# A change to a kernel

A Trainium2 kernel in raw Bass. Each change is traced through the code before it is run; then its result is given, and at the end why.

## The inputs

The reference program's inputs, by name, type and shape:

~~~text
x: float32 [4, 512, 256]
ctx_1024: float32 [4, 512, 256]
L0_ffn_kernel: bfloat16 [256, 256]
L0_ffn_input_scale: float32 [1]
L0_ffn_kernel_scale: float32 [1]
L0_ffn_bias: bfloat16 [256]
L1_xattn_Wq: float32 [256, 256]
L1_xattn_Wkv: float32 [512, 256]
L1_xattn_Wproj: float32 [256, 256]
L1_xattn_bproj: float32 [256]
L1_ffn_router_weight: float32 [8, 256]
L1_ffn_router_bias: float32 [8]
L1_ffn_gate_up_proj: float32 [8, 1024, 256]
L1_ffn_gate_up_proj_bias: float32 [8, 1024]
L1_ffn_down_proj: float32 [8, 256, 512]
L1_ffn_down_proj_bias: float32 [8, 256]
~~~

## The kernel

This version passes the check below. Parts that the changes do not touch are left out, as marked.

~~~python
from contextlib import ExitStack
import concourse.bass as bass
import numpy as np
from concourse import mybir
F32, F16, BF16, I32 = mybir.dt.float32, mybir.dt.float16, mybir.dt.bfloat16, mybir.dt.int32
ALU, ACT, AX = mybir.AluOpType, mybir.ActivationFunctionType, mybir.AxisListType
P = 128
B, S, D = 4, 512, 256
H, HD = 16, 16
T = S // P
KD = D // P
NT = B * T
E, I = 8, 512
# ... lines 14 to 30 left out
def tables():
    pos = np.arange(S, dtype=np.float64)
    base = (np.arange(0, HD, 2) + 0.4 * HD) / (1.4 * HD)
    scale = base[None, :] ** (pos / 512.0)[:, None]
# ... lines 35 to 39 left out
    for name, s, decay in (("q", scale, gamma[None, :] ** within[:, None]),
                           ("k", 1.0 / scale, gamma[None, :] ** -within[:, None])):
        cos = np.repeat(np.cos(angle) * s, 2, axis=-1)
        sin = np.repeat(np.sin(angle) * s, 2, axis=-1) * np.tile(sign, HD // 2)
# ... lines 44 to 57 left out
    out["before"] = np.tile((np.arange(E)[None, :] < np.arange(E)[:, None]).astype(np.float32)[None], (P, 1, 1))
    return out
def xattn_ffn_moe_kernel(nc, t, out):
    dram = lambda name, shape, dt: nc.dram_tensor(name, shape, dt, kind="Internal").ap()
# ... lines 62 to 64 left out
    x_d = dram("x_d", (NT, P, D), F32)
    xt_d = dram("xt_d", (2, B, P, KD, S), F16)
    with ExitStack() as both:
# ... lines 68 to 71 left out
        phase_a(nc, t, stack0_d, stack1_d, max_d, x_d, xt_d, load_w, raw)
        phase_m(nc, t, out, x_d, xt_d, raw, raw_b, w_in, load_w)
# ... lines 74 to 79 left out
def phase_a(nc, t, stack0_d, stack1_d, max_d, x_d, xt_d, load_w, raw):
    with ExitStack() as ctx:
        def sb(name, shape, dt=F32):
            return ctx.enter_context(nc.sbuf_tensor(name, shape, dt))
        def sem(name):
            return ctx.enter_context(nc.semaphore(name))
# ... lines 86 to 138 left out
        const_in = sem("const_in")
# ... lines 140 to 214 left out
        def banks_free(planned):
            order, done = [], set()
            filled = {"misc": [None, None], "sc": [None, None]}
            def emit(step):
# ... lines 219 to 228 left out
                done.add(step)
# ... lines 230 to 244 left out
        def _(sp):
            n_const = [0]
            def const(dst, src):
                sp.dma_start(dst, src).then_inc(const_in, 16)
# ... lines 249 to 332 left out
            def next_x(b, _):
                sp.wait_ge(ffn_x, (b + 1) * 2)
                sp.dma_start(x_d.rearrange("(b t) p d -> b p t d", b=B)[b], x_p[:]).then_inc(x_mid, 16)
# ... lines 336 to 343 left out
            def x_back_(b, _):
# ... lines 345 to 348 left out
                sp.dma_start(x_a[:], x_d.rearrange("(b t) p d -> b p t d", b=B)[b]).then_inc(x_back, 16)
            def out_store(b, _):
                sp.wait_ge(pr_x, (b + 1) * 2)
                sp.dma_start(x_d.rearrange("(b t) p d -> b p t d", b=B)[b], x_a[:]).then_inc(x_out, 16)
# ... lines 353 to 359 left out
        def _(pool):
# ... lines 361 to 369 left out
            def rotate_k(b, _):
# ... lines 371 to 380 left out
                for i in range(T):
                    ins = pool.tensor_tensor(k_r[:, i], k_r[:, i], ctx_s[:, i], ALU.add)
# ... lines 383 to 483 left out
        def _(dve):
# ... lines 485 to 491 left out
            def to_e4m3(v, m, dst, done):
                done(dve.tensor_scalar(m.bitcast(I32), v.bitcast(I32), 0x7F800000, None, ALU.bitwise_and))
                done(dve.tensor_scalar(m, m, 2.0 ** -6, 1.5 * 2.0 ** 20, ALU.max, ALU.mult))
                done(dve.tensor_tensor(v, v, m, ALU.add))
                done(dve.tensor_tensor(v, v, m, ALU.subtract))
                done(dve.tensor_scalar(m, v, 1.1 * 2.0 ** 119, 0.0, ALU.mult, ALU.mult))
                return dve.tensor_tensor(dst, v, m, ALU.add)
# ... lines 499 to 501 left out
            def quantise_weights(b, _):
# ... lines 503 to 505 left out
                dve.wait_ge(const_in, N_CONST * 16)
# ... lines 507 to 513 left out
            def variance(x, bn6_, mv_, ve_, nm_, s_bn, s_mv, s_ve, n):
# ... lines 515 to 522 left out
                dve.tensor_scalar(ve_[:], mv_[:, :, 1], EPS, None, ALU.add).then_inc(s_ve, 1)
# ... lines 524 to 543 left out
            def rotate(b, _):
# ... lines 545 to 555 left out
                dve.tensor_tensor(q_r[:], q_r[:], q_s[:], ALU.add).then_inc(rot_q, 1)
# ... lines 557 to 561 left out
            def state_sum(b, half):
# ... lines 563 to 568 left out
                for c in range(1, T - 1):
                    dve.wait_ge(state_ok, n + 2 * c - 1)
                    dve.tensor_tensor(state[:, c], u[:, c], state[:, c - 1], ALU.add).then_inc(state_ok, 1)
# ... lines 572 to 585 left out
            def r_add_(b, arg):
# ... lines 587 to 589 left out
                dve.tensor_tensor(xs, bank("r_outs", arg)[:, 0:P], xs, ALU.add).then_inc(r_add, 1)
            def quantise(b, i):
# ... lines 592 to 597 left out
                if i == 0:
# ... lines 599 to 601 left out
                    done(dve.tensor_scalar(m.bitcast(I32), v.bitcast(I32), 0x7F800000, None, ALU.bitwise_and))
                    done(dve.tensor_scalar(m, m, 2.0 ** -6, 1.5 * 2.0 ** 20, ALU.max, ALU.mult))
                if i == 1:
                    done(dve.tensor_tensor(v, v, m, ALU.add))
                    done(dve.tensor_tensor(v, v, m, ALU.subtract))
                if i == 2:
                    done(dve.tensor_scalar(m, v, 1.1 * 2.0 ** 119, 0.0, ALU.mult, ALU.mult))
                    need(dve, xq_tr, b * 2)
                    done(dve.tensor_tensor(flat(x_q[:]), v, m, ALU.add))
# ... lines 611 to 615 left out
            def linear_add(b, u):
# ... lines 617 to 619 left out
                dve.tensor_tensor(y_b[:], y_a[:], bias0[:, None, :].to_broadcast([P, 2, D]),
                                  ALU.add).then_inc(ffn_b, 1)
                dve.wait_ge(ffn_b, n)
                xs = x_p[:, 2 * u:2 * u + 2, :]
                dve.tensor_tensor(xs, xs, y_b[:], ALU.add).then_inc(ffn_x, 1)
# ... lines 625 to 656 left out
            def x_bias_(b, _):
                dve.wait_ge(x_back, (b + 1) * 16)
                dve.tensor_tensor(x_a[:], x_a[:], biasp[:, None, :].to_broadcast([P, T, D]), ALU.add).then_inc(x_bias, 1)
            def o_add(b, u):
# ... lines 661 to 663 left out
                dve.tensor_tensor(xs, bank("o_proj", u), xs, ALU.add).then_inc(pr_x, 1)
# ... lines 665 to 830 left out
                pe.wait_ge(o_take, b * QUADS + q + 1)
                for qt in range(T):
                    ins = pe.matmul(to[:, 4 * qt:4 * qt + 4], o_raw[:, q % 2, qt * P:(qt + 1) * P], pick[:],
                                    start=True, stop=True)
                ins.then_inc(den_mm, 1)
            def den_turn_(b, q):
                to = take("den_turn", q, (o_norm, b * QUADS + q + 1))
                pe.wait_ge(den_spread, b * QUADS + q + 1)
                for qt in range(T):
                    ins = pe.transpose(to[:, qt * P:(qt + 1) * P], rden_rows[:, qt * P:(qt + 1) * P], ident[:])
                ins.then_inc(den_turn, 1)
            def o_proj(b, u):
                to = take("o_proj", u, (pr_x, b * 2 + u + 1))
                pe.wait_ge(o_norm, (b + 1) * QUADS)
                for i in range(2):
                    tok = slice((2 * u + i) * P, (2 * u + i + 1) * P)
                    for q in range(QUADS):
                        ins = pe.matmul(to[:, i * D:(i + 1) * D], o_t[:, q, tok], wp[:, q, :],
                                        start=(q == 0), stop=(q == QUADS - 1))
                ins.then_inc(pr_mm, 1)
            def turn4(b, k):
                to = take("turn4", k, (t4_lo, b * 2 + k + 1))
                pe.wait_ge(la_out, b + 1)
                turn(to, x_an, k).then_inc(tr4, 1)
            run({"quantise_weights": quantise_weights,
                 "turn0": turn0, "state": state_, "r_scores": r_scores, "r_outs": r_outs,
                 "turn_q": turn_q, "linear": linear, "turn3": turn3, "qk": qk, "v": v, "maxima": maxima,
                 "max_turn": max_turn, "score": score, "values": values, "den": den, "den_turn": den_turn_,
                 "o_proj": o_proj, "turn4": turn4})
TURN0 = ((0, 1), (1, 1), (0, 0), (1, 0))
N_CONST = 7
CONSTS = 4
W8_STEPS = 8
QUANT_STEPS = 7
def phase_m(nc, t, out, x_d, xt_d, raw, raw_b, w_in, load_w):
    with ExitStack() as ctx:
        def sb(name, shape, dt=F32):
            return ctx.enter_context(nc.sbuf_tensor(name, shape, dt))
        def sem(name):
            return ctx.enter_context(nc.semaphore(name))
        N = B * S
        CH = N // 512
        U = CH * IT
        GU, DN = KD * 2 * I, IT * D
        WSTEP = 1024
        WP = (GU + DN) // WSTEP
        LAG = 2
        PE_LAG = 3
        x_all = sb("x_all", [P, NT, D])
        xt = [sb(f"xt{i}", [P, B, KD, S], F16) for i in range(2)]
        ident, before = sb("ident_m", [P, P]), sb("before", [P, E, E])
        wr_raw = sb("wr_raw", [P, KD, E])
        wr = [sb(f"wr{i}", [P, KD, E], F16) for i in range(2)]
        bias_r, bias_d = sb("bias_r", [P, E]), sb("bias_d", [E, D])
        logit = sb("logit", [P, NT, E])
        above, equal = sb("above", [P, NT, E * E]), sb("equal", [P, NT, E * E])
        rank, top, expo = sb("rank", [P, NT, E]), sb("top", [P, NT]), sb("expo", [P, NT, E])
        total, combine = sb("total", [P, NT]), sb("combine", [P, NT, E])
        scaled = sb("scaled", [P, E, NT])
        combine_t = sb("combine_t", [E, N])
        w = [[sb(f"w_{e}{i}", [P, GU + DN], F16) for i in range(2)] for e in range(2)]
        bias16, share = sb("bias16", [P, 2, 8]), sb("share", [P, 2, NT])
        gate, up = sb("gate", [P, 2, 512]), sb("up", [P, 2, 512])
        glu, prod = sb("glu", [P, 2, 512]), sb("prod", [P, 2, 512])
        h16 = [sb(f"h16_{i}", [P, 4, 512], F16) for i in range(2)]
        gu_ps = ctx.enter_context(nc.psum_tensor("gu_ps", [P, 4, 512], F32))
        dn_ps = ctx.enter_context(nc.psum_tensor("dn_ps", [P, 4, 512], F32))
        const_in = sem("m_const_in")
        x_in = [sem(f"m_x_in{b}") for b in range(B)]
        wr_in = sem("wr_in")
        wr_hi, wr_lo = sem("wr_hi"), sem("wr_lo")
        rt_mm = sem("rt_mm")
        rt = sem("rt")
        rt_exp = sem("rt_exp")
        ct_tr, ct_cp = sem("ct_tr"), sem("ct_cp")
        bd_mm, bd_x = sem("bd_mm"), sem("bd_x")
        w_hi, w_lo = sem("w_hi"), sem("w_lo")
        w_bias, w_share = sem("w_bias"), sem("w_share")
        gate_mm, up_mm = sem("gate_mm"), sem("up_mm")
        gate_ok, glu_ok, up_ok, prod_ok = sem("gate_ok"), sem("glu_ok"), sem("up_ok"), sem("prod_ok")
# ... lines 911 to 916 stand in the diff
                for k in range(2):
                    run_expert(k, k, False)
                if loop:
                    with engine.Fori(1, E // 2 - 1) as i:
                        for k in range(2):
                            run_expert(2 * i + k, k, False)
                else:
                    for e in range(2, E - 2):
                        run_expert(e, e % 2, False)
                for k in range(2):
                    run_expert(E - 2 + k, k, k == 1)
            return emit
        block = ctx.enter_context(nc.Block())
        @block.sync
        def _(sp):
            sp.dma_start(wr_raw[:], t["wr_t"].rearrange("(k p) e -> p k e", k=KD)).then_inc(wr_in, 16)
            for b in range(B):
                for hl in range(2):
                    sp.dma_start(xt[hl][:, b], xt_d[hl, b]).then_inc(x_in[b], 16)
            sp.dma_start(ident[:], t["ident"]).then_inc(const_in, 16)
            sp.dma_start(before[:], t["before"]).then_inc(const_in, 16)
            sp.dma_start(bias_r[:], t["L1_ffn_router_bias"][None, :].to_broadcast([P, E])).then_inc(const_in, 16)
            sp.dma_start(bias_d[:], t["L1_ffn_down_proj_bias"]).then_inc(const_in, 16)
            sp.dma_start(x_all[:], x_d.rearrange("t p d -> p t d")).then_inc(const_in, 16)
            def after(e):
                sp.wait_ge(w_lo, (e + 1) * WP)
                sp.wait_ge(w_bias, (e + 1) * 2)
            def expert(e, k, last):
                if not last:
                    after(e)
                    load_w(sp, e + 1)
            moe(expert)(sp, loop=False)
            for c in range(CH):
                sp.wait_ge(dn_x, (E - 1) * NT + 4 * c + 4)
                sp.dma_start(out.rearrange("(c t p) d -> c p t d", c=CH, t=4)[c],
                             x_all[:, 4 * c:4 * c + 4, :]).then_inc(y_out, 16)
            sp.wait_ge(y_out, CH * 16)
        def pieces():
            return [slice(i * WSTEP, (i + 1) * WSTEP) for i in range(WP)]
        @block.scalar
        def _(act):
            def split(e, k, i):
                if i == 0:
                    act.wait_ge(w_in, (e + 1) * 3 * 16)
                    need(act, dn_mm, (e - 1) * U)
                act.activation(w[k][0][:, pieces()[i]], raw[:, pieces()[i]], ACT.Copy, scale=WS).then_inc(w_hi, 1)
            def unit(e, k, u):
                n = e * U + u
                act.wait_ge(gate_ok, n + 1)
                need(act, prod_ok, n - 1)
                act.activation(glu[:, u % 2, :], gate[:, u % 2, :], ACT.Gelu_apprx_sigmoid,
                               scale=1 / WS).then_inc(glu_ok, 1)
                act.wait_ge(prod_ok, n + 1)
                need(act, dn_mm, n - 3)
                act.activation(h16[0][:, u % 4, :], prod[:, u % 2, :], ACT.Copy).then_inc(h_hi, 1)
            for i in range(WP):
                split(0, 0, i)
            act.wait_ge(wr_in, 16)
            act.activation(wr[0][:], wr_raw[:], ACT.Copy, scale=WS).then_inc(wr_hi, 1)
            for u in range(LAG):
                unit(0, 0, u)
            act.wait_ge(rt, RT_SUB)
            act.activation(expo[:], expo[:], ACT.Exp).then_inc(rt_exp, 1)
            def expert(e, k, last):
                for u in range(U):
                    if not last and u in SPLIT_AT:
                        split(e + 1, 1 - k, SPLIT_AT.index(u))
                    if u + LAG < U:
                        unit(e, k, u + LAG)
                    elif not last:
                        unit(e + 1, 1 - k, u + LAG - U)
            moe(expert)(act)
        @block.gpsimd
        def _(pool):
            def unit(e, k, u):
                n = e * U + u
# ... lines 993 to 1000 stand in the diff
                        unit(e, k, u + LAG)
                    elif not last:
                        unit(e + 1, 1 - k, u + LAG - U)
            moe(expert)(pool)
        @block.vector
        def _(dve):
            count = [0]
            def done(ins):
                count[0] += 1
                ins.then_inc(rt, 1)
                dve.wait_ge(rt, count[0])
            def split(e, k, i):
                dve.wait_ge(w_hi, e * WP + i + 1)
                dve.scalar_tensor_tensor(w[k][1][:, pieces()[i]], raw[:, pieces()[i]], WS, w[k][0][:, pieces()[i]],
                                         ALU.mult, ALU.subtract).then_inc(w_lo, 1)
                if i == 0:
                    need(dve, up_ok, (e - 1) * U)
                    dve.tensor_scalar(bias16[:, k, 0:4], raw_b[:, 0, 0:4], WS, None, ALU.mult).then_inc(w_bias, 1)
                    dve.tensor_scalar(bias16[:, k, 4:8], raw_b[:, 0, 4:8], WS, WS, ALU.mult, ALU.add).then_inc(w_bias, 1)
                    if not (isinstance(e, int) and e == 0):
                        take_share(e, k)
            def take_share(e, k):
                dve.tensor_copy(share[:, k:k + 1, :], scaled[:, bass.ds(e, 1), :]).then_inc(w_share, 1)
            def unit(e, k, u):
                n = e * U + u
                it = u % IT
                dve.wait_ge(gate_mm, n + 1)
                if u == 0:
                    dve.wait_ge(w_bias, (e + 1) * 2)
                need(dve, glu_ok, n - 1)
                dve.tensor_scalar(gate[:, u % 2, :], gu_ps[:, 2 * (u % 2), :], bias16[:, k, it:it + 1], WS * LIMIT,
                                  ALU.add, ALU.min).then_inc(gate_ok, 1)
                dve.wait_ge(up_mm, n + 1)
                dve.tensor_scalar(up[:, u % 2, :], gu_ps[:, 2 * (u % 2) + 1, :], bias16[:, k, 4 + it:5 + it],
                                  WS * (LIMIT + 1), ALU.add, ALU.min).then_inc(up_ok, 1)
                dve.wait_ge(up_ok, n + 1)
                dve.wait_ge(glu_ok, n + 1)
                need(dve, h_hi, n - 1)
                need(dve, h_lo, n - 1)
                dve.scalar_tensor_tensor(prod[:, u % 2, :], up[:, u % 2, :], WS * (1 - LIMIT), glu[:, u % 2, :],
                                         ALU.max, ALU.mult).then_inc(prod_ok, 1)
            def collect(e, k, c):
                dve.wait_ge(dn_mm, e * U + IT * (c + 1))
                if c == 0:
                    dve.wait_ge(w_share, e + 1)
                    need(dve, dn_x, e * NT)
                for i in range(4):
                    tile = 4 * c + i
                    xs = x_all[:, tile, :]
                    dve.scalar_tensor_tensor(xs, dn_ps[:, 2 * (c % 2) + i // 2, (i % 2) * D:(i % 2 + 1) * D],
                                             share[:, k, tile:tile + 1], xs, ALU.mult, ALU.add).then_inc(dn_x, 1)
            for i in range(WP):
                split(0, 0, i)
            dve.wait_ge(wr_hi, 1)
            dve.scalar_tensor_tensor(wr[1][:], wr_raw[:], WS, wr[0][:], ALU.mult, ALU.subtract).then_inc(wr_lo, 1)
            for u in range(LAG):
                unit(0, 0, u)
            dve.wait_ge(const_in, N_CONST_M * 16)
            dve.wait_ge(rt_mm, 1)
            flat = lambda a: a[:].rearrange("p t e -> p (t e)")
            per_expert = lambda a: a[:].to_broadcast([P, NT, E])
            done(dve.tensor_scalar(flat(logit), dn_ps[:, 0, 0:NT * E], 1 / WS, None, ALU.mult))
            done(dve.tensor_tensor(logit[:], logit[:], bias_r[:, None, :].to_broadcast([P, NT, E]), ALU.add))
            square = lambda a: a[:].rearrange("p t (i j) -> p t i j", i=E)
            this, other = logit[:, :, :, None].to_broadcast([P, NT, E, E]), logit[:, :, None, :].to_broadcast([P, NT, E, E])
            dve.tensor_tensor(square(above), other, this, ALU.is_gt)
            done(dve.tensor_tensor(square(equal), other, this, ALU.is_equal))
            done(dve.tensor_tensor(equal[:], equal[:], before[:].rearrange("p i j -> p (i j)")[:, None, :]
                                   .to_broadcast([P, NT, E * E]), ALU.mult))
            done(dve.tensor_tensor(above[:], above[:], equal[:], ALU.add))
            done(dve.tensor_reduce(rank[:], square(above), AX.X, ALU.add))
            dve.tensor_scalar(rank[:], rank[:], TOPK - 0.5, None, ALU.is_lt)
            done(dve.tensor_reduce(top[:], logit[:], AX.X, ALU.max))
            done(dve.tensor_tensor(expo[:], logit[:], top[:, :, None].to_broadcast([P, NT, E]), ALU.subtract))
            assert count[0] == RT_SUB
            dve.wait_ge(rt_exp, 1)
            done(dve.tensor_tensor(expo[:], expo[:], rank[:], ALU.mult))
            done(dve.tensor_reduce(total[:], expo[:], AX.X, ALU.add))
            done(dve.reciprocal(total[:], total[:]))
            done(dve.tensor_tensor(combine[:], expo[:], total[:, :, None].to_broadcast([P, NT, E]), ALU.mult))
            done(dve.tensor_scalar(scaled[:].rearrange("p e t -> p t e"), combine[:], 1 / (WS * WS), None, ALU.mult))
            assert count[0] == RT_STEPS
            for c in range(4):
                dve.wait_ge(ct_tr, c + 1)
                dve.tensor_copy(combine_t[:, c * 512:(c + 1) * 512], dn_ps[0:E, c, :]).then_inc(ct_cp, 1)
            for u in range(NT // 2):
                dve.wait_ge(bd_mm, u + 1)
                xs = x_all[:, 2 * u:2 * u + 2, :].rearrange("p t d -> p (t d)")
                dve.tensor_tensor(xs, dn_ps[:, u % 4, :], xs, ALU.add).then_inc(bd_x, 1)
            dve.wait_ge(bd_x, NT // 2)
            take_share(0, 0)
            def expert(e, k, last):
                for u in range(U):
                    if not last and u in SPLIT_AT:
                        split(e + 1, 1 - k, SPLIT_AT.index(u))
                    if u + LAG < U:
                        unit(e, k, u + LAG)
                    elif not last:
                        unit(e + 1, 1 - k, u + LAG - U)
                    if u % IT == IT - 1:
                        collect(e, k, u // IT)
            moe(expert)(dve)
        @block.tensor
        def _(pe):
            THREE = ((0, 0), (0, 1), (1, 0))
            def gate_up(e, k, u):
                n = e * U + u
                c, it = u // IT, u % IT
                if u == 0:
                    pe.wait_ge(w_lo, (e + 1) * WP)
                for g, (mm, ok) in enumerate(((gate_mm, gate_ok), (up_mm, up_ok))):
                    need(pe, ok, n - 1)
                    for j, (wi, xi) in enumerate(THREE):
                        for kd in range(KD):
                            col = kd * 2 * I + g * I + it * P
                            ins = pe.matmul(gu_ps[:, 2 * (u % 2) + g, :], w[k][wi][:, col:col + P], xt[xi][:, c, kd, :],
                                            start=(j == 0 and kd == 0), stop=(j == 2 and kd == KD - 1))
                    ins.then_inc(mm, 1)
            def down(e, k, u):
                c, it = u // IT, u % IT
                pe.wait_ge(h_lo, e * U + u + 1)
                if it == 0:
                    need(pe, dn_x, e * NT + 4 * (c - 1))
                    if isinstance(e, int) and e == 0 or c == 0:
                        pe.wait_ge(bd_x, NT // 2)
                for i in range(4):
                    for j, (hi, wi) in enumerate(THREE):
                        ins = pe.matmul(dn_ps[:, 2 * (c % 2) + i // 2, (i % 2) * D:(i % 2 + 1) * D],
                                        h16[hi][:, u % 4, i * P:(i + 1) * P],
                                        w[k][wi][:, GU + it * D:GU + (it + 1) * D],
                                        start=(it == 0 and j == 0 and i % 2 == 0), stop=(it == IT - 1 and j == 2),
# ... lines 1132 to 1137 stand in the diff
                pe.wait_ge(x_in[b], 2 * 16)
            pe.wait_ge(wr_lo, 1)
            for tile in range(NT):
                b, tok = tile // T, slice((tile % T) * P, (tile % T + 1) * P)
                for j, (xi, wi) in enumerate(THREE):
                    for k in range(KD):
                        ins = pe.matmul(dn_ps[:, 0, tile * E:(tile + 1) * E], xt[xi][:, b, k, tok], wr[wi][:, k, :],
                                        start=(j == 0 and k == 0), stop=(j == 2 and k == KD - 1))
            ins.then_inc(rt_mm, 1)
            for u in range(LAG, PE_LAG):
                gate_up(0, 0, u)
            pe.wait_ge(rt, RT_STEPS)
            for c in range(4):
                for i in range(4):
                    ins = pe.transpose(dn_ps[0:E, c, i * P:(i + 1) * P], combine[:, 4 * c + i, :], ident[:])
                ins.then_inc(ct_tr, 1)
            for u in range(NT // 2):
                if u < 4:
                    pe.wait_ge(ct_cp, 4)
                else:
                    pe.wait_ge(bd_x, u - 3)
                for i in range(2):
                    tile = 2 * u + i
                    ins = pe.matmul(dn_ps[:, u % 4, i * D:(i + 1) * D], combine_t[:, tile * P:(tile + 1) * P], bias_d[:],
                                    start=True, stop=True)
                ins.then_inc(bd_mm, 1)
            def expert(e, k, last):
                for u in range(U):
                    if u + PE_LAG < U:
                        gate_up(e, k, u + PE_LAG)
                    elif not last:
                        gate_up(e + 1, 1 - k, u + PE_LAG - U)
                    down(e, k, u)
            moe(expert)(pe)
RT_SUB, RT_STEPS = 8, 13
SPLIT_AT = [3, 6, 9]
ORDER = {
     "rotate_k": ((5,), (35,), (175,), (438,)),
     "split_ctx": ((0,), (106,), (277,), (570,)),
     "split_ctx_low": ((1,), (110,), (282,), (575,)),
     "stats": ((2, 108, 132), (150, 280, 359), (393, 573, 673), (718, 894, 988)),
     "root": ((3, 113, 133), (151, 289, 363), (398, 579, 680), (726, 895, 993)),
     "normalise": ((4, 118, 134), (153, 298, 367), (403, 581, 684), (733, 898, 999)),
     "rotate": ((6,), (156,), (410,), (740,)),
     "turn0": ((8, 12, 23, 30), (103, 107, 162, 171), (274, 286, 418, 432), (567, 583, 746, 760)),
     "turn0_high": ((9, 16, 27, 33), (109, 111, 165, 176), (284, 292, 422, 439), (577, 587, 750, 766)),
     "turn0_low": ((11, 19, 29, 34), (112, 114, 168, 182), (291, 304, 427, 443), (580, 591, 755, 770)),
     "turn0_store": ((14, 21, 31, 36), (115, 117, 170, 186), (296, 307, 429, 448), (582, 593, 757, 775)),
     "stack0": ((40, 64), (184, 212), (442, 495), (769, 825)),
     "state": ((7, 15), (46, 81), (191, 232), (462, 534)),
     "state_sum": ((10, 17), (47, 90), (193, 236), (465, 539)),
     "state_low": ((13, 20), (83, 104), (230, 275), (517, 568)),
     "r_scores": ((48, 50, 56, 61, 74, 79, 85, 91), (198, 200, 204, 209, 229, 237, 246, 252), (466, 474, 483, 491,
        516, 526, 532, 540), (794, 802, 809, 821, 846, 853, 858, 866)),
     "r_mask": ((49, 52, 60, 65, 76, 82, 89, 94), (199, 202, 207, 213, 234, 242, 249, 257), (469, 479, 489, 496, 521,
        530, 535, 542), (798, 807, 812, 826, 851, 855, 862, 869)),
     "r_high": ((51, 55, 67, 70, 78, 86, 92, 97), (201, 205, 210, 217, 238, 247, 253, 261), (476, 484, 492, 502, 525,
        531, 541, 553), (801, 813, 822, 832, 852, 859, 867, 873)),
     "r_low": ((54, 58, 69, 72, 84, 87, 93, 100), (203, 206, 215, 224, 241, 250, 256, 266), (481, 488, 499, 507, 528,
        537, 544, 558), (805, 819, 829, 838, 857, 864, 871, 880)),
     "r_outs": ((63, 66, 73, 77, 88, 95, 99, 102), (208, 214, 222, 228, 248, 258, 264, 273), (490, 497, 508, 512, 538,
        549, 555, 565), (811, 827, 834, 854, 863, 870, 879, 886)),
     "r_add": ((68, 71, 75, 80, 96, 98, 101, 105), (211, 218, 226, 231, 251, 262, 268, 276), (493, 501, 511, 518, 547,
        554, 561, 569), (816, 833, 840, 860, 868, 874, 884, 890)),
     "quantise": ((119, 120, 121), (313, 317, 324), (592, 595, 617), (906, 907, 927)),
     "turn_q": ((122, 123), (331, 333), (624, 645), (934, 955)),
     "copy_q": ((124, 125), (334, 340), (630, 650), (940, 960)),
     "linear": ((126, 127), (342, 345), (653, 659), (963, 969)),
     "linear_scale": ((128, 130), (346, 350), (657, 666), (967, 976)),
     "linear_add": ((129, 131), (348, 355), (662, 668), (972, 979)),
     "turn3": ((135, 137), (375, 378), (689, 695), (1005, 1008)),
     "turn3_take": ((138, 139), (379, 381), (694, 699), (1007, 1013)),
     "qk": ((32, 37, 140, 141), (145, 167, 384, 387), (396, 425, 703, 716), (741, 753, 1015, 1024)),
     "qk_high": ((38, 41, 143, 147), (155, 172, 388, 392), (408, 431, 708, 721), (743, 759, 1019, 1030)),
     "qk_low": ((39, 44, 144, 148), (163, 177, 390, 401), (420, 434, 713, 736), (748, 762, 1021, 1041)),
     "qk_store": ((43, 45, 146, 149), (179, 181, 394, 406), (523, 524, 717, 739), (847, 848, 1025, 1046)),
     "v": ((22, 26), (53, 59), (520, 529), (842, 850)),
     "v_take": ((24, 28), (57, 62), (527, 536), (849, 856)),
     "stack1": ((154, 157, 158, 159), (400, 404, 453, 514), (724, 727, 780, 836), (1034, 1035, 1071, 1117)),
     "next_ctx": ((18,), (116,), (290,), (1315,)),
# ... lines 1218 to 1303 left out
~~~

## The check

Each version is built for the chip and then run in the instruction-level simulator with its race detector on. The run must end, and the outputs must be finite and agree with the reference within bounds. A version can fail by a data race, a semaphore race, a deadlock, NaN or inf, wrong values, a read of memory that it has not written, or a refusal by the build. The simulator fills memory that was never written with NaN and refuses most reads of bytes that still belong to an earlier tile. The race detector takes semaphore waits and drains, with what follows from them, as order. Queue order serves between TensorE's matmuls and transposes, except in the row-tile case below; on another engine it does not order a compute instruction's write after an earlier compute instruction's read, whatever the distance. It also counts as data races, when nothing orders them, two engines on one PSUM bank and 32-partition quadrant, reads included; two matmuls from different row tiles of one tiling mode into one bank and quadrant; and two Pool instructions in which different Q7 cores both read or both write the same 16 partitions, the cores being counted from each operand's start partition. A wait on an engine's compute instruction covers its earlier compute instructions. Most reads of SBUF or PSUM bytes last written under another tensor's name are refused, padding included.

## Change 1, to the kernel above

~~~diff
--- before.py
+++ after.py
@@ -911,6 +911,8 @@
         h_hi, h_lo = sem("h_hi"), sem("h_lo")
         dn_mm, dn_x = sem("dn_mm"), sem("dn_x")
         y_out = sem("y_out")
+        tsem, tg, tg2, tw = sem("tsem"), sem("tg"), sem("tg2"), sem("tw")
+        idx, gx = sb("idx", [P, 1], I32), sb("gx", [P, D])
         N_CONST_M = 5
         def moe(run_expert):
             def emit(engine, loop=True):
@@ -993,8 +995,16 @@
                 pool.wait_ge(h_hi, n + 1)
                 pool.tensor_tensor(h16[1][:, u % 4, :], prod[:, u % 2, :], h16[0][:, u % 4, :],
                                    ALU.subtract).then_inc(h_lo, 1)
+            pool.iota(idx[:], pattern=[[0, 1]], base=0, channel_multiplier=1).then_inc(tsem, 1)
             for u in range(LAG):
                 unit(0, 0, u)
+            pool.wait_ge(tsem, 1)
+            pool.indirect_dma_start(out=gx[:], out_offset=None, in_=x_d.rearrange("t p d -> (t p) d"),
+                in_offset=bass.IndirectOffsetOnAxis(ap=idx[:, 0:1], axis=0), bounds_check=N - 1, oob_is_err=False).then_inc(tg, 16)
+            pool.wait_ge(tg, 16)
+            pool.indirect_dma_start(out=x_d.rearrange("t p d -> (t p) d"), out_offset=bass.IndirectOffsetOnAxis(ap=idx[:, 0:1], axis=0), in_=gx[:], in_offset=None,
+                bounds_check=N - 1, oob_is_err=False, compute_op=ALU.add).then_inc(tg2, 16)
+            pool.wait_ge(tg2, 16)
             def expert(e, k, last):
                 for u in range(U):
                     if u + LAG < U:
@@ -1132,6 +1142,10 @@
                                         skip_group_check=True)
                 ins.then_inc(dn_mm, 1)
             pe.wait_ge(x_in[0], 2 * 16)
+            pe.wait_ge(tsem, 1)
+            pe.wait_ge(w_lo, WP)
+            r = pe.value_load(idx[1:2, 0:1], min_val=0, max_val=7)
+            pe.matmul(dn_ps[:, 3, 0:P], w[0][0][:, bass.ds(r * 128, 128)], xt[0][:, 0, 0, 0:P], start=True, stop=True)
             for u in range(LAG):
                 gate_up(0, 0, u)
             for b in range(1, B):
~~~

### Trace

1. The hunks, in order.
- Hunk 1 adds semaphores `tsem`, `tg`, `tg2`, `tw` (`tw` is never used again in the diff) and SBUF tensors `idx` ([128, 1] int32, 4 bytes a partition) and `gx` ([128, 256] fp32, 1024 bytes a partition).
- Hunk 2, on gpsimd: an `iota` into `idx` before the two leading `unit` calls. After them come an indirect gather from DRAM `x_d` into `gx` (`tg`) and an indirect scatter with `compute_op=ALU.add` from `gx` back into `x_d` (`tg2`), with waits.
- Hunk 3, on TensorE: waits on `tsem` and `w_lo`, a `value_load` of `idx[1:2, 0:1]`, and a matmul into `dn_ps` bank 3 with a register-offset slice of `w[0][0]`.

2. Constants. B = 4, S = 512, D = 256, so NT = 16, N = 2048, KD = 2. IT is used as I / P = 4, as the 4-column bias slices and the four `h16` slots agree. GU = 2048, DN = 1024, WP = 3072 / 1024 = 3, CH = 4, U = 16, LAG = 2, PE_LAG = 3. The growth of 1028 bytes a partition is small beside tensors such as `x_all` at 16 KiB.

3. `idx`: who writes it, and when is it read? `pool.iota(idx[:], pattern=[[0, 1]], base=0, channel_multiplier=1)` gives partition p the value p, on all 128 partitions, and raises `tsem` to 1. The gather follows `pool.wait_ge(tsem, 1)`; the scatter is later in the same stream. TensorE reads `idx[1:2, 0:1]` after `pe.wait_ge(tsem, 1)`. Nothing writes `idx` a second time. Closed by those two waits.

4. Do the new Pool instructions clash with their neighbours? After the iota, `unit(0, 0, 0)` executes `pool.tensor_tensor` on `h16[1]`, `prod` and `h16[0]`; none of these is `idx`. All operands start at partition 0, so each core keeps its own 16 partitions. No conflict.

5. The semaphores. `tsem` has one increment of 1 and two waiters for 1. `tg` gets 16 from one DMA and `tg2` gets 16 from one DMA, each awaited at 16 on its own semaphore. `pe.wait_ge(w_lo, WP)` asks for 3: DVE's three `split(0, 0, i)` calls supply 1, 2, 3 before anything else raises `w_lo`, and `gate_up(0, 0, 0)` asks for the same 3. No partial DMA counts are mixed.

6. Can the TensorE waits hang? `tsem` depends only on the iota, the first new Pool instruction and one with no wait. `w_lo` = 3 needs `w_hi` 1 to 3 from ScalarE, which needs `w_in` at 48, and for e = 0 no visible TensorE result stands in front of those splits. DVE's `split(0, 0, i)` precedes its first `gate_mm` wait. No cycle: TensorE continues, and the waits added to Pool are on its own iota and DMAs.

7. The register matmul. Partition 1 of `idx` holds 1, so r = 1 and the slice is columns 128 to 255 of `w[0][0]`. At the declared maximum, 7, it ends at 1024, inside 3072. Piece 0 covers columns 0 to 1023, written by ScalarE; `w_lo` is raised by DVE after `wait_ge(w_hi, ...)`, so the wait covers that write. `xt[0][:, 0, 0, 0:P]` was loaded under `x_in[0]`, awaited at 32 just above. Both operands are fp16 with K = 128 and M = 128; the output is 128 fp32 columns, inside one 2 KiB bank.

8. Does the matmul spoil bank 3? It uses `start=True, stop=True` and nobody reads the product. The next users of bank 3 are the transposes of c = 3 into `dn_ps[0:E, 3, ...]`, on TensorE itself, and then the bias matmuls for u = 3 with `start=True`. DVE first reads bank 3 after `ct_tr` reaches 4, and that wait covers the earlier matmul. The first expert `down` into bank 3 restarts its region on `it == 0`. Closed.

9. The gather. `gx` is written in all 128 rows by indices 0 to 127, all below `N - 1`, and read by the scatter only after `pool.wait_ge(tg, 16)`. The source is `x_d`, written in phase a; the code separating the phases is partly left out, and the printed SP load of `x_d` relies on the same separation. Concurrent reads of `x_d` by SP are harmless to this step.

10. Is the scatter legal? The Trainium skill's page DMA: Bandwidth & Descriptors ties accumulation during a DMA to the GpSimd queue, which this uses, and asks for unique destination indices. 0 to 127 are unique, so the duplicate-row fault does not arise. It also asks that no other access to the same bytes run beside an accumulate, so the other users of `x_d` rows 0 to 127 have to be found.

11. The other access. SP issues `sp.dma_start(x_all[:], x_d.rearrange("t p d -> p t d")).then_inc(const_in, 16)`, which reads all 16 tiles, so rows 0 to 127 (tile 0) as well. The scatter adds `gx` to exactly these rows, doubling them. The question is whether anything orders that read before the write.

12. What has Pool waited for when it issues the scatter? `unit(0, 0, 0)` and `unit(0, 0, 1)` wait for `h_hi` at 1 and 2, then come `tsem` 1 and `tg` 16. Backwards from `h_hi` 2:
- ScalarE waited for `gate_ok`, `prod_ok`, `w_in` and `wr_in`.
- DVE waited for `gate_mm`, `up_mm`, `up_ok`, `w_hi`, `w_bias`, `wr_hi` and `glu_ok`.
- TensorE waited for `x_in[0]`, `w_lo` and `tsem`.

`const_in` appears nowhere in this chain. The visible wait on it is DVE's `dve.wait_ge(const_in, N_CONST_M * 16)`, which stands after `for u in range(LAG): unit(0, 0, u)`, so the two units reach Pool without it.

13. Could an earlier SP completion cover the read? `x_in[0]` belongs to the first pair of `xt` loads and `wr_in` to the DMA before them; both are issued before the `x_all` load. A completion of an earlier DMA says nothing about a later one. The same DMA page states that nothing orders DMAs across the 16 engines and that the completion semaphore is the ordering available. The read on SP's queue and the write on Pool's queue are therefore unordered.

14. Does the result suffer too? If the read wins, `x_all` holds x; if the scatter wins, tile 0 holds 2x and the output is off. The values depend on timing, while the missing order exists on every schedule. After that load, phase m's printed code has no further reader of `x_d`.

15. Weighing. The index tensor, the semaphores, the register matmul and bank 3 close. The fault is the scatter-add into `x_d` rows 0 to 127 against SP's load of `x_all` from the same rows, with no wait on `const_in` in Pool's past. It is certain to be unordered, while wrong values are only possible. The forecast is a data race in DRAM on `x_d`.

Verdict before the run: it fails with a data race (chance of passing: 5 in 100).

### Result

The version failed with a data race.

~~~text
RaceCondition: Single-core race (core 0)
WRITE(x_d) without proper synchronization with prior op READ(x_d) that updates m_const_in to 80, but this WRITE only waited on m_const_in >= 0. Both are SDMA packets (numbered per (queue, engine) ring, over the whole run, in the order their producers registered them): prior is packets on HWDGE queue of SP (qSPDynamicHW) engines 0,1,2,3,4,5,6,7,8,9,10,11,12,13,14,15 (#468 on engine 0); current is packet #1 on SWDGE queue 0 (qPoolDynamic) engine 0: different DMA queues, and nothing but a waited semaphore orders packets across queues. Remedy: wait the earlier DMA's semaphore before issuing the la [cut]
Prior Instruction I-7166 :  SP DMACopy out=[dt.float32@x_all_set:[[4096, 128], [256, 16], [1, 256]]] in=[dt.float32@x_d_set:[[256, 128], [32768, 16], [1, 256]]] queue=qSPDynamicHW mode=Copy oob_is_err=True cce_op=AluOpType.bypass single_packet=False ant_dge_precooked=True  update:S[m_const_in]+=16
Current Instruction I-7940 :  PL DMACopy out=[dt.float32@x_d_set:[[256, 2048], [1, 256]]] in=[dt.float32@gx_set:[[256, 128], [1, 256]], dt.int32@idx_set:[[1, 128], [1, 1]], R[Pool_val_2047_7938]] queue=qPoolDynamic mode=Copy oob_is_err=False cce_op=AluOpType.add single_packet=False ant_dge_precooked=False  update:S[tg2]+=16
~~~

## Trying a fix

Steps 11 to 13 found it: the prior READ(x_d), I-7166, is SP's x_all load, bringing m_const_in to 80; the WRITE, I-7940, is Pool's scatter, whose own count is m_const_in >= 0. Pool must wait for N_CONST_M * 16 = 80 before the scatter.

~~~diff
--- before.py
+++ after.py
@@ -1003,4 +1003,5 @@
                 in_offset=bass.IndirectOffsetOnAxis(ap=idx[:, 0:1], axis=0), bounds_check=N - 1, oob_is_err=False).then_inc(tg, 16)
             pool.wait_ge(tg, 16)
+            pool.wait_ge(const_in, N_CONST_M * 16)
             pool.indirect_dma_start(out=x_d.rearrange("t p d -> (t p) d"), out_offset=bass.IndirectOffsetOnAxis(ap=idx[:, 0:1], axis=0), in_=gx[:], in_offset=None,
                 bounds_check=N - 1, oob_is_err=False, compute_op=ALU.add).then_inc(tg2, 16)
~~~

The full count of 80 includes the x_all load, so its read of x_d ends before the scatter writes, and x_all keeps the old values. The five constant DMAs stand before every wait in SP's printed phase m stream and need nothing from Pool, so no cycle arises. What remains is a second fault hidden behind the first, such as the register matmul or a left-out user of x_d; both look unlikely. Chance of passing: 91 in 100.

The patched version passed the check.

The run confirms that the wait for the full count orders SP's read before the scatter, and that no second fault lay behind it; the patched version was not run on a chip. The patch cures the fault and keeps the whole change. It gives up the overlap of the scatter with the five constant loads.

## Why change 1 failed

The rule is that only a waited completion semaphore orders DMAs on different queues; it comes from the message and from the DMA page of the Trainium skill. Before the change the load needed no such wait, because the printed phase m code had no writer of `x_d`. A chip would be exposed too: if the scatter lands first, tile 0 of `x_all` is doubled (not run).

The trace in hindsight. The forecast was right, for the real cause. Step 12 decided it, by listing Pool's waits and finding no `const_in` behind them; step 13 rightly ruled out the earlier SP semaphores.

Step 14 is too broad in "no further reader of `x_d`": the added gather also reads `x_d`, and nothing orders it after SP's load; step 9 had noted that it reads alongside.

Step 9 rested on left-out code for the separation of the phases, step 2 on an inferred IT, and step 6 on the visible lines only for the loading of `w_in`. The patched version settles for the simulator that the register matmul, bank 3, `idx` and the semaphores of steps 3 to 8 hold.

To carry over. When a change adds a DMA that writes a DRAM tensor, list every other DMA that reads or writes the same bytes, on any queue. For each pair, check that the engine that issues the later DMA has waited, directly or through its chain, for the earlier one's full completion count. Without a wait, queue order serves only within one ring of one DMA engine, and only for a later write after an earlier read.
